# A change to a kernel

A Trainium2 kernel in raw Bass. Each change is traced through the code before it is run; then its result is given, and at the end why.

## The inputs

From the reference program:

~~~python
kernel_name = 'mk_recurrent_d2_jaxref_r8_7746d0'
~~~

The reference program's inputs, by name, type and shape:

~~~text
L0_attn_x: float32 [16, 256, 128]
L0_attn_Wq: float32 [128, 128]
L0_attn_bq: float32 [128]
L0_attn_Wk: float32 [128, 128]
L0_attn_bk: float32 [128]
L0_attn_Wv: float32 [128, 128]
L0_attn_bv: float32 [128]
L0_attn_Wo: float32 [128, 128]
L0_attn_bo: float32 [128]
L0_attn_rel_bias: float32 [16, 257]
L0_ffn_W1: float32 [8, 128, 512]
L0_ffn_b1: float32 [8, 512]
L0_ffn_W2: float32 [8, 512, 128]
L0_ffn_b2: float32 [8, 128]
L0_ffn_gate_W: float32 [128, 8]
L0_ffn_shared_W: float32 [128, 128]
L0_ffn_shared_b: float32 [128]
L0_ffn_gamma: float32 [128]
L0_ffn_beta: float32 [128]
L1_attn_norm_weight: float32 [128]
L1_attn_w_qkv: float32 [384, 128]
L1_attn_temperature: float32 [8, 1, 1]
L1_attn_w_out: float32 [128, 128]
L1_ffn_rW1: float32 [128, 256]
L1_ffn_rb1: float32 [256]
L1_ffn_rW2: float32 [256, 4]
L1_ffn_rb2: float32 [4]
L1_ffn_We1: float32 [4, 128, 512]
L1_ffn_be1: float32 [4, 512]
L1_ffn_We2: float32 [4, 512, 128]
L1_ffn_be2: float32 [4, 128]
~~~

## The kernel

This version passes the check below. Parts that the changes do not touch are left out, as marked.

~~~python
import concourse.bass as bass
from concourse import mybir
from contextlib import ExitStack
NB, S, D = 16, 256, 128
P = 128
T = NB * S // P
H0, DK = 16, 8
MAXREL = 128
NREL = 2 * MAXREL + 1
E0, E1, HID = 8, 4, 512
HC = HID // P
# ... lines 12 to 17 stand in the diff
TOK = NB * S
EROWS = 4
NOWHERE = 1e6
def tiles_for(experts):
    n = (TOK * TOPK - experts) // TS + experts
    return -(-n // NWB) * NWB
NJ0, NJ1 = tiles_for(E0), tiles_for(E1)
# ... lines 25 to 28 left out
TERMS = sum(n for _, _, n in RUNS)
STK = (TERMS + 1) * DK
STORES = 2 * len(RUNS)
HALF = P // 2
BW = S + P
# ... lines 34 to 37 left out
QSCALE = float(DK) ** -0.5
OFF = -1e30
class Steps:
    def __init__(self, eng, sem):
        self.eng, self.sem, self.base, self.k, self.it, self.per = eng, sem, 0, 0, None, 0
    def did(self, ins):
        self.k += 1
        return ins.then_inc(self.sem, 1)
    def sync(self):
        at = self.base + self.k
        self.eng.wait_ge(self.sem, at if self.it is None else self.it * self.per + at)
# ... lines 49 to 56 left out
def staged(eng, stages):
    head = 2 * -(-max(lag for _, lag in stages) // 2)
# ... lines 59 to 64 left out
    with eng.Fori(0, (NB - head) // 2) as it:
        for v in range(2):
            for stage, lag in stages:
                at = head + v - lag
                stage(it * 2 + at, at % 2, it + at // 2)
    for i in range(NB, NB + max(lag for _, lag in stages)):
        peeled(i)
def some(ap, at, n):
    return ap[:, at:at + n] if isinstance(at, int) else ap[:, bass.ds(at, n)]
def one(ap, at):
    return ap[:, at, :] if isinstance(at, int) else ap[:, bass.ds(at, 1), :].rearrange("p o d -> p (o d)")
def over(ap, n):
    return bass.AP(tensor=ap.tensor, offset=ap.offset, ap=list(ap.ap) + [[0, n]])
def mid(ap, n):
    a = list(ap.ap)
    return bass.AP(tensor=ap.tensor, offset=ap.offset, ap=[a[0], [0, n]] + a[1:])
def build(nc, x, wpack, vectors, shb, relb, wcat0, wcat1, out):
    fp32, bf16, i32, u32 = mybir.dt.float32, mybir.dt.bfloat16, mybir.dt.int32, mybir.dt.uint32
    ALU, ACT, AX = mybir.AluOpType, mybir.ActivationFunctionType, mybir.AxisListType
    ext_dram = nc.dram_tensor("ext_dram", [2, H0, EXT], fp32, kind="Internal").ap()
# ... lines 85 to 87 left out
    ctx = ExitStack()
    with ctx:
        def sb(name, shape, dt=fp32):
            return ctx.enter_context(nc.sbuf_tensor(name, shape, dt))
        def sem(name):
            return ctx.enter_context(nc.semaphore(name))
# ... lines 94 to 102 left out
        biasT = sb("biasT", [P, H0, BW])
        biasA = sb("biasA", [P, H0, BW], bf16)
        packed = sb("packed", [P, WPACK])
        at = 0
        parts = []
        for n in PACK:
            parts.append(packed[:, at:at + n])
            at += n
# ... lines 111 to 117 left out
        ext_sb = sb("ext_sb", [H0, EXT])
        extr_sb = sb("extr_sb", [H0, EXT])
# ... lines 120 to 122 left out
        identb = sb("identb", [P, P], bf16)
# ... lines 124 to 153 left out
        work = sb("work", [P, 13312])
        def carve():
            at = [0]
            def take(n, dt=fp32):
                words = n if dt == fp32 else n // 2
                a = work[:, at[0]:at[0] + words]
                at[0] += words
                assert at[0] <= 13312, at
                return a if dt == fp32 else a.bitcast(dt)
# ... lines 163 to 180 stand in the diff
        wb = [take(WROW) for _ in range(NWB)]
        xg = [take(2 * XW).rearrange("p (s w) -> p s w", s=2) for _ in range(2)]
        hb = [take(HC * TS).rearrange("p (c s) -> p c s", c=HC) for _ in range(2)]
        yb = [take(2 * D).rearrange("p (s d) -> p s d", s=2) for _ in range(2)]
        yid = [take(2).bitcast(i32) for _ in range(NWB)]
        yw = [take(2) for _ in range(NWB)]
        take = carve()
        cc = [take(D) for _ in range(2)]
        uu = take(NB * D).rearrange("p (b o) -> p b o", b=NB)
        pr = [take(2 * D) for _ in range(2)]
        x2 = [take(2 * D).rearrange("p (j d) -> p j d", j=2) for _ in range(2)]
        x2T = [take(2 * P) for _ in range(2)]
        nsq = take(2 * NB).rearrange("p (b k) -> p b k", b=NB)
        rin = take(2 * NB).rearrange("p (b k) -> p b k", b=NB)
        nt1, nt2 = take(2 * NB), take(2 * NB)
        gk = [take(D) for _ in range(2)]
        gm = [take(D) for _ in range(2)]
        at1 = [take(D) for _ in range(2)]
        an = [take(D) for _ in range(2)]
        ms = [take(D) for _ in range(2)]
        ps_ = [take(D) for _ in range(2)]
# ... lines 202 to 215 stand in the diff
        block = ctx.enter_context(nc.Block())
        def phase_sems(phase, l, names):
            return {n: sem(f"{phase}{l}_{n}") for n in names}
        PRE = ["xs", "xs_saved", "T", "xT", "gs", "lg"]
        pre = [phase_sems("pre", 0, PRE + ["sh", "shg", "qkv", "qkf", "v", "split", "pieces", "stored0", "stored1"]),
               phase_sems("pre", 1, PRE + ["rh1", "rhs"])]
        ROU = ["lgx", "exped", "A", "cum", "routed", "scattered"]
# ... lines 223 to 228 left out
        s_out, s_x2 = sem("out_stored"), sem("x_back")
        A0 = phase_sems("attend", 0, ["init", "stk00", "stk01", "stk10", "stk11", "v_sb", "A", "Ared", "mT", "nmT", "M0", "M1", "B", "S", "E", "PV", "oTs",
                                      "To", "on", "Tn", "onT", "wo", "s", "s2"])
        A1 = phase_sems("attend", 1, ["x2", "C", "Cs", "U", "pr", "nn", "nns",
                            "x2b", "T", "x2T", "G", "gk", "GT", "gm", "mx", "exp", "rs", "an", "M", "Ms", "Pm", "Ps", "F", "s"])
# ... lines 234 to 236 left out
        def _(sp):
# ... lines 238 to 241 left out
            for dst, src in ((packed[:, :], wpack), (vec[:, :], vectors.partition_broadcast(P)),
                             (shb_sb[:, :], shb.unsqueeze(0))):
                sp.dma_start(dst, src).then_inc(s_w, 16)
# ... lines 245 to 248 left out
            sp.dma_start(strip, bass.AP(tensor=ext_dram.tensor, offset=0, ap=[[1, P], [EXT, H0], [1, BW]])
# ... lines 250 to 258 left out
            with sp.Fori(0, NB // 2) as it:
                for u in range(2):
                    b = it * 2 + u
                    sp.wait_ge(pre[0]["pieces"], b + 1)
                    for i in range(2):
                        r = 0
                        for qp, kp, n in RUNS:
                            dst = stk_dram[i, bass.ds(b * D, D), r:r + n, :]
                            src = pieces[u][:, kp:kp + n, S:2 * S] if i else bass.AP(
                                tensor=pieces[u].tensor, offset=pieces[u].offset + qp * 2 * S,
                                ap=[list(pieces[u].ap)[0], [0, n], [1, S]])
                            sp.dma_start(dst, src).then_inc(pre[0][f"stored{u}"], 16)
                            r += n
            sp.dma_start(biasT[:, :, :], bass.AP(tensor=ext_dram.tensor, offset=H0 * EXT, ap=[[1, P], [EXT, H0], [1, BW]])
# ... lines 273 to 279 stand in the diff
                    rows = slice(e * HALF, e * HALF + STK)
                    ts = slice(g * 4, g * 4 + 4)
                    def src(i):
# ... lines 283 to 289 stand in the diff
                    sp.dma_start(qst[u][e * HALF + STK - 1:e * HALF + STK, g * 4:g * 4 + 4, :],
                                 nmaxT[g][e:H0 // 2:2, :]).then_inc(A0[f"M{g}"], 16)
            for b in range(2):
                for g in range(2):
                    load_stacks(b, b, g)
            store_empty(0)
            place_maxima(0, 0, 0)
            with sp.Fori(0, NB // 2 - 1) as it:
# ... lines 298 to 307 stand in the diff
            place_maxima(NB - 1, 1, 1)
            store_empty(1)
            for l, nj in enumerate((NJ0, NJ1)):
                m = moe[l]
                xgv = xg_dram[l].rearrange("(j s p) w -> j p s w", s=2, p=P)
                wcat = (wcat0, wcat1)[l]
                def load(j, v):
# ... lines 315 to 317 left out
                    src = xgv[j] if isinstance(j, int) else xgv[bass.ds(j, 1)].rearrange("o p s w -> p (o s) w")
                    sp.dma_start(xg[u], src).then_inc(m[f"xg{u}"], 16)
                    sp.wait_ge(m["y"], j + 1)
                    at = widx[0:1, j:j + 1] if isinstance(j, int) else widx[0:1, bass.ds(j, 1)]
                    row = sp.value_load(at, min_val=0, max_val=((E0, E1)[l] - 1) * P)
                    sp.dma_start(wb[v], wcat[bass.ds(row, P), :]).then_inc(m[f"W{v}"], 16)
# ... lines 324 to 330 stand in the diff
                sp.wait_ge(m["stored0"], 16 * nj)
                sp.wait_ge(m["stored1"], 16 * nj)
                yv = yg_dram[l][0:TOPK * TOK, :].rearrange("(k t p) d -> p k t d", k=TOPK, p=P)
                for q in range(4):
                    for k in range(TOPK):
                        sp.dma_start(yy[:, k, q * 8:q * 8 + 8, :], yv[:, k, q * 8:q * 8 + 8, :]).then_inc(com[l][f"g{q}"], 16)
# ... lines 337 to 342 left out
        def _(pool):
# ... lines 344 to 376 left out
            g.tensor_copy(identb[:, :], ident[:, :]).then_inc(s_c, 1)
            def save(l):
                m = pre[l]
                with pool.Fori(0, NB // 2) as it:
                    for u in range(2):
                        b = it * 2 + u
                        pool.wait_ge(m["xs"], b + 1)
                        g.tensor_copy(xn_sb[l][:, bass.ds(b * 2, 2), 0:D], xs[u][:, :, :]).then_inc(m["xs_saved"], 1)
            def route_and_scatter(l):
# ... lines 386 to 388 left out
                for k in range(TOPK):
                    st.did(g.tensor_scalar(xn_sb[l][:, :, D], tokf[:, :], float(k * TOK), None, ALU.add))
                    st.link(g.tensor_copy(xn_sb[l][:, :, D + 1], wk[k][:, :]))
                    for t in range(T):
                        g.indirect_dma_start(
                            out=xg_dram[l], out_offset=bass.IndirectOffsetOnAxis(ap=sloti[k][:, t:t + 1].bitcast(u32), axis=0),
                            in_=xn_sb[l][:, t, :], in_offset=None).then_inc(rou[l]["scattered"], 16)
                    pool.wait_ge(rou[l]["scattered"], 16 * T * (k + 1))
            def store_outputs(l, nj):
                m = moe[l]
                with pool.Fori(0, nj // NWB) as it:
                    for v in range(NWB):
                        j, u = it * NWB + v, v % 2
                        outputs = pool.to_reg(j + 5)
                        pool.wait_ge(m["ids"], 3 + v)
                        pool.wait_ge(m["y"], outputs)
                        for s_ in range(2):
                            g.indirect_dma_start(
                                out=yg_dram[l], out_offset=bass.IndirectOffsetOnAxis(ap=yid[v][:, s_:s_ + 1].bitcast(u32), axis=0),
                                in_=yb[u][:, s_, :], in_offset=None).then_inc(m[f"stored{u}"], 16)
# ... lines 409 to 416 stand in the diff
            route_and_scatter(1)
            store_outputs(1, NJ1)
        @block.tensor
        def _(pe):
            mm, tr = nc.tensor.matmul, nc.tensor.transpose
            pe.wait_ge(s_c, 10)
            pe.wait_ge(s_w, 16 * NW)
            def pre_pe(l):
                m = pre[l]
                def transposes(b, u, turn):
                    pe.wait_ge(m["xs"], b + 1)
                    pe.wait_ge(m["xT"], b + 1)
                    tr(bank[u][:, 0:P], xs[u][:, 0, :], ident[:, :])
                    tr(bank[u][:, P:2 * P], xs[u][:, 1, :], ident[:, :]).then_inc(m["T"], 1)
                def project(b, u, turn):
                    pe.wait_ge(m["xT"], b + 3)
                    pe.wait_ge(m["qkf"], b + 1)
                    for i in range(2):
                        last = mm(bank[6 + u][:, i * S:(i + 1) * S], wqk_sb[:, i * D:(i + 1) * D], xT[u][:, :],
                                  start=True, stop=True)
                    last.then_inc(m["qkv"], 1)
# ... lines 438 to 440 left out
                    for j in range(2):
                        mm(bank[2 + u][:, S + j * D:S + (j + 1) * D], xT[u][:, j * P:(j + 1) * P], wv_sb[:, :],
                           start=True, stop=True)
                        mm(bank[2 + u][:, j * E0:(j + 1) * E0], xT[u][:, j * P:(j + 1) * P], gate_sb[:, :],
                           start=True, stop=True)
                        o = bank[4 + u][:, j * D:(j + 1) * D]
                        mm(o, xT[u][:, j * P:(j + 1) * P], shw_sb[:, :], start=True, stop=False)
                        last = mm(o, ones[0:1, :], shb_sb[:, :], start=False, stop=True)
                    last.then_inc(m["gs"], 1)
                def router_hidden(b, u, turn):
                    pe.wait_ge(m["xT"], b + 3)
                    pe.wait_ge(m["rhs"], b + 1)
                    for c in range(2):
                        last = mm(bank[4 + u][:, c * S:(c + 1) * S], rw1_sb[:, c * P:(c + 1) * P], xT[u][:, :],
                                  start=True, stop=True)
                    last.then_inc(m["rh1"], 1)
                def router_logits(b, u, turn):
                    pe.wait_ge(m["rhs"], b + 3)
                    pe.wait_ge(m["lg"], b + 1)
                    for j in range(2):
                        for c in range(2):
                            last = mm(bank[2 + u][:, j * E1:(j + 1) * E1], rh[u][:, c, j * P:(j + 1) * P],
                                      rw2_sb[:, c, :], start=(c == 0), stop=(c == 1))
                    last.then_inc(m["gs"], 1)
# ... lines 465 to 467 left out
                    staged(pe, [(transposes, 1), (router_hidden, 2), (router_logits, 3)])
            def route_pe(l, ne):
                pe.wait_ge(rou[l]["A"], 1)
                pe.wait_ge(pre[l]["lg"], 2 + NB)
                mm(bank[0][:, 0:T * ne], below[:, :], rt[3][:, 0:T * ne], start=True, stop=True)
                mm(bank[1][:, 0:T * ne], ones[:, :], rt[3][:, 0:T * ne], start=True, stop=True).then_inc(rou[l]["cum"], 1)
# ... lines 474 to 517 stand in the diff
                last.then_inc(a["To"], 1)
            def transpose_back(b):
                pe.wait_ge(a["on"], b * 2 + 2)
                for q in range(2):
                    last = tr(PX[:, q * P:(q + 1) * P], on[:, q, :], ident[:, :])
                last.then_inc(a["Tn"], 1)
            def project_out(b):
                pe.wait_ge(a["onT"], b + 1)
# ... lines 526 to 566 stand in the diff
            project_out(NB - 1)
            def experts(l, nj):
                m = moe[l]
                XT, HP, YP = bank[0:2], (bank[2:4], bank[4:6]), bank[6:8]
                def transposes(j, u, half):
                    pe.wait_ge(m[f"xg{u}"], half * 16 + 16)
                    pe.wait_ge(m["xT"], j + 1)
                    tr(XT[u][:, 0:P], xg[u][:, 0, 0:D], ident[:, :])
                    tr(XT[u][:, P:2 * P], xg[u][:, 1, 0:D], ident[:, :]).then_inc(m["T"], 1)
                def up(j, v, fourth):
# ... lines 577 to 580 left out
                    for c in range(HC):
                        last = mm(HP[u][c // 2][:, (c % 2) * TS:(c % 2 + 1) * TS], wb[v][:, c * P:(c + 1) * P], xT[u][:, :],
                                  start=True, stop=True)
                        if c % 2:
                            last.then_inc(m["up"], 1)
                def down(j, v):
# ... lines 587 to 589 left out
                    for s_ in range(2):
                        for c in range(HC):
                            last = mm(YP[u][:, s_ * D:(s_ + 1) * D], hb[u][:, c, s_ * P:(s_ + 1) * P],
                                      wb[v][:, HID + c * D:HID + (c + 1) * D], start=(c == 0), stop=(c == HC - 1))
                    last.then_inc(m["down"], 1)
# ... lines 595 to 616 left out
            a = A1
            pe.wait_ge(s_wf, 1)
            def gram(b, u, turn):
                pe.wait_ge(a["x2"], b + 1)
                pe.wait_ge(a["Cs"], b + 1)
                for j in range(2):
                    last = mm(bank[u][:, 0:D], x2[u][:, j, :], x2[u][:, j, :], start=(j == 0), stop=(j == 1))
                last.then_inc(a["C"], 1)
            def gram_times_weights(b, u, turn):
                pe.wait_ge(a["Cs"], b + 3)
                pe.wait_ge(a["pr"], b + 1)
                mm(bank[2 + u][:, 0:2 * D], cc[u], wqk1_sb[:, :], start=True, stop=True).then_inc(a["U"], 1)
            def norms(b, u, turn):
                pe.wait_ge(a["pr"], b + 3)
                pe.wait_ge(a["nns"], b + 1)
                for k in range(2):
                    last = mm(bank[4 + u][:, k:k + 1], pr[u][:, k * D:(k + 1) * D], ones[:, 0:1], start=True, stop=True)
                last.then_inc(a["nn"], 1)
            staged(pe, [(gram, 1), (gram_times_weights, 2), (norms, 3)])
            pe.wait_ge(a["nns"], NB + 2)
            def similarity(b, u, turn):
                pe.wait_ge(a["gk"], b + 1)
                mm(bank[2 + u][:, 0:D], wqk1_sb[:, D:2 * D], one(uu, b), start=True, stop=True).then_inc(a["G"], 1)
            def transpose_similarity(b, u, turn):
                pe.wait_ge(a["gk"], b + 3)
                pe.wait_ge(a["gm"], b + 1)
                tr(bank[4 + u][:, 0:P], gk[u], ident[:, :]).then_inc(a["GT"], 1)
            def weights_times_out(b, u, turn):
                pe.wait_ge(a["an"], b + 3)
                pe.wait_ge(a["Ms"], b + 1)
                mm(bank[6][:, 0:D], an[u], wo1_sb[:, :], start=True, stop=True).then_inc(a["M"], 1)
            def times_values(b, u, turn):
                pe.wait_ge(a["Ms"], b + 2)
                pe.wait_ge(a["Ps"], b + 1)
                mm(bank[1][:, 0:D], wv1_sb[:, :], ms[u], start=True, stop=True).then_inc(a["Pm"], 1)
            def transpose_rows(b, u, turn):
                pe.wait_ge(a["x2b"], b + 1)
                pe.wait_ge(a["x2T"], b + 2)
                tr(bank[0][:, 0:P], x2[u][:, 0, :], ident[:, :])
                tr(bank[0][:, P:2 * P], x2[u][:, 1, :], ident[:, :]).then_inc(a["T"], 1)
            def rows_times_all(b, u, turn):
# ... lines 658 to 660 left out
                for j in range(2):
                    last = mm(bank[7][:, j * D:(j + 1) * D], x2T[u][:, j * P:(j + 1) * P], ps_[u], start=True, stop=True)
                last.then_inc(a["F"], 1)
            staged(pe, [(similarity, 0), (transpose_similarity, 1), (weights_times_out, 3), (transpose_rows, 4),
                        (times_values, 4), (rows_times_all, 5)])
            experts(1, NJ1)
        @block.scalar
        def _(act):
            A = nc.scalar.activation
            act.sem_inc(pre[0]["xT"], 2)
# ... lines 671 to 678 stand in the diff
                act.sem_inc(A1[n], c)
            act.wait_ge(s_w, 16 * NW)
            A(et_c, temp_c, ACT.Exp).then_inc(s_act, 1)
            act.wait_ge(s_wf, 1)
            def pre_act(l):
                m = pre[l]
                def transposed(b, u, turn):
                    act.wait_ge(m["T"], b + 1)
                    act.wait_ge(m["gs"], b + 1)
                    A(xT[u][:, :], bank[u][:, 0:2 * P], ACT.Copy).then_inc(m["xT"], 1)
                def projected(b, u, turn):
                    act.wait_ge(m["qkv"], b + 1)
                    act.wait_ge(m["split"], b * 3 + 2)
                    A(qkf[u][:, 0:S], bank[6 + u][:, 0:S], ACT.Identity, scale=QSCALE, bias=bqs_c)
                    A(qkf[u][:, S:2 * S], bank[6 + u][:, S:2 * S], ACT.Identity, bias=bk_c).then_inc(m["qkf"], 1)
                    act.wait_ge(m["gs"], b + 3)
                    A(some(sh_sb, b * 2, 2), bank[4 + u][:, 0:2 * D].rearrange("p (j d) -> p j d", j=2), ACT.Copy
                      ).then_inc(m["sh"], 1)
                def hidden(b, u, turn):
                    act.wait_ge(m["rh1"], b + 3)
                    act.wait_ge(m["gs"], b + 1)
                    A(rh[u][:, 0, :], bank[4 + u][:, 0:S], ACT.Gelu, bias=rb1_sb[:, 0:1])
                    A(rh[u][:, 1, :], bank[4 + u][:, S:2 * S], ACT.Gelu, bias=rb1_sb[:, 1:2]).then_inc(m["rhs"], 1)
                if l == 0:
                    staged(act, [(transposed, 1), (projected, 2)])
                    act.wait_ge(s_strip, 16)
                    A(biasA[:, :, :], bass.AP(tensor=strip.tensor, offset=strip.offset + BW - 1,
                                              ap=[list(strip.ap)[0], [BW, H0], [-1, BW]]), ACT.Copy).then_inc(s_ba, 1)
                    act.wait_ge(m["sh"], NB + 2)
                    A(sh_sb, sh_sb, ACT.Gelu).then_inc(m["shg"], 1)
                else:
                    staged(act, [(hidden, 2)])
            def route_act(l, ne):
                act.wait_ge(rou[l]["lgx"], 1)
                A(rt[0][:, 0:T * ne], rt[0][:, 0:T * ne], ACT.Exp).then_inc(rou[l]["exped"], 1)
# ... lines 714 to 753 stand in the diff
            act.wait_ge(pre[0]["v"], NB + 2)
            fetch_values(0, 0)
            copy_maxima(0, 0)
            attend_act(0, 0, first=True)
            with act.Fori(0, NB // 2 - 1) as it:
                attend_act(it * 2 + 1, 1)
                attend_act(it * 2 + 2, 0)
            attend_act(NB - 1, 1, ahead=False)
            copy_group(NB - 1, 3)
            add_value_bias(NB - 1)
            def experts(l, nj):
                m = moe[l]
                with act.Fori(0, nj // NWB) as it:
                    for v in range(NWB):
# ... lines 768 to 770 left out
                        for c in range(HC):
# ... lines 772 to 774 left out
                            A(hb[u][:, c, :], bank[2 + 2 * u + c // 2][:, (c % 2) * TS:(c % 2 + 1) * TS], ACT.Gelu,
                              bias=wb[v][:, bc:bc + 1]).then_inc(m["gelu"], 1)
            def silus(l):
                for q in range(4):
                    act.wait_ge(com[l]["z"], q + 1)
                    A(yy[:, 0, q * 8:q * 8 + 8, :], yy[:, 0, q * 8:q * 8 + 8, :], ACT.Silu).then_inc(com[l]["silu"], 1)
            experts(0, NJ0)
            act.wait_ge(com[0]["stats"], 1)
            for t in range(8, T):
                ins = A(yy[:, 0, t, :], yy[:, 0, t, :], ACT.Identity, scale=rstd[:, t:t + 1], bias=var[:, t:t + 1])
# ... lines 785 to 789 left out
            a = A1
            def copy_gram(b, u, turn):
                act.wait_ge(a["C"], b + 3)
                act.wait_ge(a["U"], b + 1)
                A(cc[u], bank[u][:, 0:D], ACT.Copy).then_inc(a["Cs"], 1)
            staged(act, [(copy_gram, 1)])
            def exponents(b, u, turn):
                act.wait_ge(a["mx"], b + 1)
                act.wait_ge(a["an"], b + 1)
                A(at1[u], gm[u], ACT.Exp, bias=nm1[u], accum_out=sm1[u]).then_inc(a["exp"], 1)
            def copy_product(b, u, turn):
                act.wait_ge(a["M"], b + 3)
                act.wait_ge(a["Pm"], b + 1)
                A(ms[u], bank[6][:, 0:D], ACT.Copy).then_inc(a["Ms"], 1)
            def copy_rows(b, u, turn):
                act.wait_ge(a["T"], b + 3)
                act.wait_ge(a["F"], b + 1)
                A(x2T[u], bank[0][:, 0:2 * P], ACT.Copy).then_inc(a["x2T"], 1)
            def scale_product(b, u, turn):
                act.wait_ge(a["Pm"], b + 3)
                A(ps_[u], bank[1][:, 0:D], ACT.Copy, scale=nw_c).then_inc(a["Ps"], 1)
# ... lines 811 to 814 left out
        def _(dve):
            V = nc.vector
            st = Steps(dve, s_dve)
            for m in pre:
                dve.sem_inc(m["lg"], 2)
                dve.sem_inc(m["gs"], 2)
            dve.sem_inc(pre[0]["v"], 2)
            dve.sem_inc(pre[0]["split"], 6)
            for u in range(2):
# ... lines 824 to 831 stand in the diff
            for n, c in (("pr", 2), ("nns", 2), ("gk", 2), ("gm", 2), ("s", 1), ("U", 2), ("F", 2), ("C", 2), ("nn", 2),
                         ("GT", 2), ("exp", 2), ("M", 2), ("an", 2), ("Pm", 2), ("T", 2)):
                dve.sem_inc(A1[n], c)
            def rsqrt(y, v, t1, t2, shape_i=None):
                yi, vi = y.bitcast(i32), v.bitcast(i32)
                st.link(V.tensor_scalar(t1.bitcast(i32), vi, 1, None, ALU.logical_shift_right))
                st.link(V.tensor_scalar(yi, t1.bitcast(i32), -1.0, float(0x5f3759df), ALU.mult, ALU.add))
                for _ in range(3):
# ... lines 840 to 843 left out
            def take_stats(src, q):
                for t in range(q * 8, q * 8 + 8):
                    st.did(V.bn_stats(stats[:, t, :], src(t)))
# ... lines 847 to 859 left out
            def pre_dve(l, ne):
                m = pre[l]
                src = (x_sb, xres)[l]
                def normalise(b, u, turn):
                    if not isinstance(b, int) or b >= 2:
                        dve.wait_ge(m["T"], b - 1)
                        dve.wait_ge(m["xs_saved"], b - 1)
                    for j in range(2):
                        t = b * 2 + j
                        last = V.tensor_scalar(xs[u][:, j, :], one(src, t), some(mean, t, 1), some(rstd, t, 1),
                                               ALU.subtract, ALU.mult)
                    last.then_inc(m["xs"], 1)
                def transposed(b, u, turn):
# ... lines 873 to 875 left out
                def split(b, u, turn):
                    dve.wait_ge(m["qkf"], b + 3)
                    dve.wait_ge(m[f"stored{u}"], turn * (STORES * 16) + STORES * 16)
                    hi, mi, lo = (pieces[u][:, c, :] for c in range(3))
                    V.tensor_copy(hi, qkf[u]).then_inc(m["split"], 1)
                    dve.wait_ge(m["split"], b * 3 + 7)
                    V.tensor_tensor(qkr, qkf[u], hi, ALU.subtract).then_inc(m["split"], 1)
                    dve.wait_ge(m["split"], b * 3 + 8)
                    V.tensor_copy(mi, qkr).then_inc(m["split"], 1)
                    dve.wait_ge(m["split"], b * 3 + 9)
                    V.tensor_tensor(lo, qkr, mi, ALU.subtract).then_inc(m["pieces"], 1)
                def logits(b, u, turn):
# ... lines 888 to 900 left out
            def route(l, ne, nj, wcat_rows=P):
# ... lines 902 to 915 left out
                for k in range(TOPK):
                    src = logit if k == 0 else e1
# ... lines 918 to 923 left out
                    st.link(V.tensor_tensor(e2, src, over(tmpa[:, :], ne), ALU.is_equal))
# ... lines 925 to 929 left out
                V.tensor_tensor(rt[3][:, 0:n], hot[0][:, 0:n], hot[1][:, 0:n], ALU.add).then_inc(r["A"], 1)
# ... lines 931 to 944 left out
                first = et_(rt[1])[:, :, 0]
                cnt, tend, tmp, off = (e[:, 0:ne] for e in ecnt)
                st.link(V.tensor_tensor(cnt, et_(rt[0])[:, :, T - 1], first, ALU.subtract))
# ... lines 948 to 952 left out
                st.link(V.scalar_tensor_tensor(off, tmp, float(TS), first, ALU.mult, ALU.subtract))
# ... lines 954 to 966 left out
            V.tensor_copy(ext_sb[:, 0:lo], ext_sb[:, lo:lo + 1].broadcast_to([H0, lo])).then_inc(s_edge, 1)
            V.tensor_copy(ext_sb[:, hi:EXT], ext_sb[:, hi - 1:hi].broadcast_to([H0, EXT - hi])).then_inc(s_edge, 1)
            dve.wait_ge(s_edge, 2)
            es = ext_sb[:, :]
            V.tensor_copy(extr_sb[:, :], bass.AP(tensor=es.tensor, offset=es.offset + EXT - 1, ap=[list(es.ap)[0], [-1, EXT]])
# ... lines 972 to 978 left out
            V.tensor_scalar(wqk1_sb[:, :], wqk1_sb[:, :], nw_c, None, ALU.mult).then_inc(s_wf, 1)
            pre_dve(0, E0)
            dve.wait_ge(s_c, 10)
            dve.wait_ge(pre[0]["sh"], NB + 2)
            for i in (4, 5):
                V.memset(bank[i][:, :], 0.0).then_inc(A0["init"], 1)
# ... lines 985 to 1007 stand in the diff
                V.tensor_tensor(on[:, q, :].rearrange("p (h d) -> p h d", d=DK), o[:, :, 0:DK],
                                over(rden[:, q, :], DK), ALU.mult).then_inc(a["on"], 1)
            def keep_result(b):
                dve.wait_ge(a["wo"], b + 1)
                dst = s_sb[:, 2 * b:2 * b + 2, :] if isinstance(b, int) else s_sb[:, bass.ds(b * 2, 2), :]
# ... lines 1013 to 1028 stand in the diff
                attend_dve(it * 2 + 2)
            attend_dve(NB - 1, ahead=False)
            for q in range(2):
                normalise_outputs(NB - 1, q)
            keep_result(NB - 1)
            def experts(l, nj):
                m = moe[l]
                def copy_rows(j, v, half):
# ... lines 1037 to 1040 left out
                    if not isinstance(j, int) or j >= NWB:
                        dve.wait_ge(m[f"stored{u}"], half * 32 - 32)
                    V.tensor_tensor(yid[v], xg[u][:, :, D], spare[:, j * 2:j * 2 + 2] if isinstance(j, int) else
                                    spare[:, bass.ds(j * 2, 2)], ALU.min)
                    V.tensor_copy(yw[v], xg[u][:, :, D + 1]).then_inc(m["ids"], 1)
                def outputs(j, v, half):
                    u = v % 2
                    dve.wait_ge(m["down"], j + 3)
                    if not isinstance(j, int) or j >= 2:
# ... lines 1050 to 1093 left out
            for q in range(4):
                z, r_, s_ = (b_[:, q * 8:q * 8 + 8, :] for b_ in (yy[:, 0], xres, s_sb))
# ... lines 1096 to 1106 left out
            a = A1
# ... lines 1108 to 1110 left out
            def scale_rows(b, u, name, used):
                dve.wait_ge(a[used], b + 1)
                for j in range(2):
                    t = b * 2 + j
                    last = V.tensor_scalar(x2[u][:, j, :], one(xn1, t)[:, 0:D] if isinstance(t, int) else
                                           xn1[:, bass.ds(t, 1), 0:D].rearrange("p o d -> p (o d)"),
                                           some(rrms, t, 1), None, ALU.mult)
                last.then_inc(a[name], 1)
            def products(b, u, turn):
# ... lines 1120 to 1123 left out
            def keep_norms(b, u, turn):
                dve.wait_ge(a["nn"], b + 3)
                V.tensor_copy(one(nsq, b), bank[4 + u][:, 0:2]).then_inc(a["nns"], 1)
            staged(dve, [(lambda b, u, turn: scale_rows(b, u, "x2", "C"), 0), (products, 2), (keep_norms, 3)])
# ... lines 1128 to 1132 left out
            def inverse_norm(b, k):
                return rin[:, b, k:k + 1] if isinstance(b, int) else rin[:, bass.ds(b, 1), k]
            def scale_by_keys(b, u, turn):
# ... lines 1136 to 1138 left out
            def scale_by_queries(b, u, turn):
# ... lines 1140 to 1145 left out
            def normalise_weights(b, u, turn):
# ... lines 1147 to 1149 left out
                dve.wait_ge(a["M"], b + 1)
                V.tensor_scalar(an[u], at1[u], rs1[u], None, ALU.mult).then_inc(a["an"], 1)
            def keep_result1(b, u, turn):
# ... lines 1153 to 1155 left out
            staged(dve, [(scale_by_keys, 0), (scale_by_queries, 1), (normalise_weights, 2),
                         (lambda b, u, turn: scale_rows(b, u, "x2b", "T"), 3), (keep_result1, 5)])
# ... lines 1158 to 1160 left out
            for q in range(4):
                z, r_, s_ = (b_[:, q * 8:q * 8 + 8, :] for b_ in (yy[:, 0], xres, s_sb))
# ... lines 1163 to 1203 left out
~~~

## The check

Each version is built for the chip and then run in the instruction-level simulator with its race detector on. The run must end, and the outputs must be finite and agree with the reference within bounds. A version can fail by a data race, a semaphore race, a deadlock, NaN or inf, wrong values, a read of memory that it has not written, or a refusal by the build. The simulator fills memory that was never written with NaN and refuses most reads of bytes that still belong to an earlier tile.

## Change 1, to the kernel above

~~~diff
--- before.py
+++ after.py
@@ -12,6 +12,7 @@
 H1, DH1 = 8, 16
 TS = 256
 TOPK = 2
+NPAIR = H0 // 2
 NSC = 4
 NWB = 4
 XW = D + 2
@@ -163,18 +164,17 @@
             return take
         take = carve()
         qst = [take(H0 // 2 * S, bf16).rearrange("p (t s) -> p t s", s=S) for _ in range(2)]
-        kst = [take(H0 * S, bf16).rearrange("p (t e s) -> p t e s", e=2, s=S) for _ in range(2)]
+        kst = [take(H0 // 2 * S, bf16).rearrange("p (t s) -> p t s", s=S) for _ in range(2)]
         strip = work[:, 0:H0 * BW].rearrange("p (h u) -> p h u", h=H0)
         vaug = [take(2 * H0 * (DK + 1)).rearrange("p (k h c) -> p k h c", k=2, h=H0) for _ in range(2)]
         nmax = take(2 * H0, bf16).rearrange("p (q h) -> p q h", q=2)
         nmaxT = [take(S, bf16) for _ in range(2)]
-        scores = [take(2 * S) for _ in range(NSC)]
-        probs = [take(2 * S) for _ in range(NSC)]
+        scores = [take(4 * S) for _ in range(NSC)]
         oT = take(4 * S).rearrange("p (g s) -> p g s", g=4)
         on = take(2 * D).rearrange("p (q d) -> p q d", q=2)
         onT = take(2 * P)
         rden = take(2 * H0).rearrange("p (q h) -> p q h", q=2)
-        qkf, qkr = scores[0:2], scores[2]
+        qkf, qkr = [s[:, 0:2 * S] for s in scores[0:2]], scores[2][:, 0:2 * S]
         pieces = [yyf[:, TOK + u * 3 * S:TOK + (u + 1) * 3 * S].bitcast(bf16).rearrange("p (c s) -> p c s", c=3)
                   for u in range(2)]
         take = carve()
@@ -202,14 +202,15 @@
         nm1 = [take(1) for _ in range(2)]
         sm1 = [take(1) for _ in range(2)]
         rs1 = [take(1) for _ in range(2)]
-        bank = [ctx.enter_context(nc.psum_tensor(f"bank{i}", [P, 512], fp32)) for i in range(8)]
+        wide = [ctx.enter_context(nc.psum_tensor(f"wide{i}", [P, 1024], fp32)) for i in range(4)]
+        bank = [wide[i // 2][:, i % 2 * 512:(i % 2 + 1) * 512] for i in range(8)]
         bq_c, bk_c, bv_c, nw_c, temp_c = (cols[:, i:i + 1] for i in range(5))
         bqs_c, et_c = (more[:, i:i + 1] for i in range(2))
         s_x = [sem(f"x{q}_loaded") for q in range(4)]
         s_w, s_wf = sem("weights_loaded"), sem("weights_folded")
         s_c, s_cc = sem("constants_made"), sem("constant_steps")
         s_relb, s_edge, s_extd, s_strip = sem("relb_loaded"), sem("edges_filled"), sem("ext_stored"), sem("strip_loaded")
-        s_bt, s_ba, s_stk0 = sem("biasT_loaded"), sem("biasA_made"), sem("stacks_zeroed")
+        s_bt, s_ba = sem("biasT_loaded"), sem("biasA_made")
         s_zero, s_fill = sem("zero_made"), sem("last_rows_stored")
         s_xgz = [sem(f"xg{l}_emptied") for l in range(2)]
         s_dve, s_pool, s_act = sem("dve_steps"), sem("pool_steps"), sem("act_steps")
@@ -273,7 +274,7 @@
                          ).then_inc(s_bt, 16)
             for u in range(2):
                 sp.wait_ge(pre[0][f"stored{u}"], (NB // 2 + 1) * STORES * 16)
-            sp.wait_ge(s_stk0, 1)
+            sp.wait_ge(s_ba, 1)
             sp.wait_ge(s_fill, 32)
             def load_stacks(b, u, g):
                 for e in range(2):
@@ -283,7 +284,7 @@
                         heads = stk_dram[i, b * D:b * D + D] if isinstance(b, int) else stk_dram[i, bass.ds(b * D, D)]
                         return heads.rearrange("(t e d) r s -> (d r) t e s", e=2, d=DK)[:, ts, e, :]
                     sp.dma_start(qst[u][rows, ts, :], src(0)).then_inc(A0[f"stk{u}{g}"], 16)
-                    sp.dma_start(kst[u][rows, ts, e, :], src(1)).then_inc(A0[f"stk{u}{g}"], 16)
+                    sp.dma_start(kst[u][rows, ts, :], src(1)).then_inc(A0[f"stk{u}{g}"], 16)
             def place_maxima(n, u, g):
                 sp.wait_ge(A0["nmT"], n * 2 + (g + 1))
                 for e in range(2):
@@ -298,10 +299,10 @@
                 for u in range(2):
                     b = it * 2 + u
                     place_maxima(b, u, 1)
-                    sp.wait_ge(A0["B"], b * 16 + (32 + 8))
+                    sp.wait_ge(A0["B"], b * NPAIR + NPAIR // 2)
                     load_stacks(b + 2, u, 0)
                     place_maxima(b + 1, 1 - u, 0)
-                    sp.wait_ge(A0["B"], b * 16 + (32 + 16))
+                    sp.wait_ge(A0["B"], b * NPAIR + NPAIR)
                     load_stacks(b + 2, u, 1)
             place_maxima(NB - 2, 0, 1)
             place_maxima(NB - 1, 1, 0)
@@ -324,7 +325,7 @@
                 sp.wait_ge(rou[l]["scattered"], 16 * TOPK * T)
                 if l == 0:
                     sp.dma_start(xres, xv).then_inc(s_x2, 16)
-                sp.wait_ge((A0, A1)[l]["s"], NB + (2, 1)[l])
+                sp.wait_ge((A0, A1)[l]["s"], NB + 1)
                 with sp.Fori(0, nj // NWB) as it:
                     for v in range(NWB):
                         load(it * NWB + v, v)
@@ -409,8 +410,6 @@
             for u in range(2):
                 g.memset(vaug[u], 1.0).then_inc(A0["init"], 1)
             save(0)
-            pool.wait_ge(s_ba, 1)
-            g.memset(work[:, 0:H0 * BW], 0.0).then_inc(s_stk0, 1)
             route_and_scatter(0)
             store_outputs(0, NJ0)
             save(1)
@@ -474,44 +473,58 @@
             pre_pe(0)
             route_pe(0, E0)
             a = A0
-            PA, PB, PO, PX, PY = bank[0:2], bank[2:4], bank[4:6], bank[6], bank[7]
-            PXh = PX[:, :].bitcast(bf16)
-            def max_scores(n, u, pair, i):
-                t, qt = i // 2, i % 2
-                o = PA[i % 2]
-                if i % 8 == 0:
-                    pe.wait_ge(a[f"stk{u}{i // 8}"], pair * 64 + 64)
-                pe.wait_ge(a["Ared"], n * 16 + (i + 1))
-                mm(o[:, :], qst[u][:, t, qt * P:(qt + 1) * P], kst[u][:, t, :, :], start=True, stop=False)
-                v = P * (1 - qt)
-                mm(o[:, :], identb[:, :], biasA[:, 2 * t:2 * t + 2, v:v + S], start=False, stop=True).then_inc(a["A"], 1)
+            PA, PB, PO, PM, PX, PY = wide[0], wide[1], bank[4], bank[5], bank[6], bank[7]
+            PMh = PM.bitcast(bf16)
+            def pair_rows(e):
+                return slice(e * HALF, e * HALF + STK)
+            def max_scores(n, u, turn, t):
+                if t % 4 == 0:
+                    pe.wait_ge(a[f"stk{u}{t // 4}"], turn * 64 + 64)
+                if not isinstance(n, int) or n or t:
+                    pe.wait_ge(a["Ared"], n * NPAIR + t)
+                for e in range(2):
+                    b_ = biasA[:, 2 * t + e, :]
+                    mm(PA[:, e * 2 * S:(e + 1) * 2 * S], identb[:, :],
+                       bass.AP(tensor=b_.tensor, offset=b_.offset, ap=[list(b_.ap)[0], [P, 2], [1, S]]),
+                       start=True, stop=False)
+                for c in range(2):
+                    qt = 1 - c
+                    for e in range(2):
+                        last = mm(PA[:, (2 * e + c) * S:(2 * e + c + 1) * S], qst[u][pair_rows(e), t, qt * P:(qt + 1) * P],
+                                  kst[u][pair_rows(e), t, :], start=False, stop=c == 1)
+                last.then_inc(a["A"], 1)
             def transpose_maxima(n, g):
-                pe.wait_ge(a["Ared"], n * 16 + (8 * g + 10))
+                pe.wait_ge(a["Ared"], n * NPAIR + (4 * g + 4))
+                if not isinstance(n, int) or n or g:
+                    pe.wait_ge(a["nmT"], n * 2 + g)
                 for q in range(2):
-                    last = tr(PXh[0:H0 // 2, q * P:(q + 1) * P], nmax[:, q, 8 * g:8 * g + 8], identb[:, :])
+                    last = tr(PMh[0:H0 // 2, q * P:(q + 1) * P], nmax[:, 1 - q, 8 * g:8 * g + 8], identb[:, :])
                 last.then_inc(a["mT"], 1)
-            def exp_scores(b, u, h):
-                o = PB[h % 2]
-                if h % 8 == 0:
-                    pe.wait_ge(a[f"M{h // 8}"], b * 32 + 32)
-                pe.wait_ge(a["S"], b * 16 + (h + 1))
+            def exp_scores(b, u, t):
+                if t % 4 == 0:
+                    pe.wait_ge(a[f"M{t // 4}"], b * 32 + 32)
+                if not isinstance(b, int) or b or t:
+                    pe.wait_ge(a["S"], b * NPAIR + t)
                 for k in range(2):
-                    last = mm(o[:, k * S:(k + 1) * S], kst[u][:, h // 2, h % 2, k * P:(k + 1) * P], qst[u][:, h // 2, :],
-                              start=True, stop=True)
+                    for e in range(2):
+                        last = mm(PB[:, (2 * e + k) * S:(2 * e + k + 1) * S], kst[u][pair_rows(e), t, k * P:(k + 1) * P],
+                                  qst[u][pair_rows(e), t, :], start=True, stop=True)
                 last.then_inc(a["B"], 1)
-            def weigh_values(b, u, h):
-                gr, i = h // 4, h % 4
-                pe.wait_ge(a["E"], b * 16 + (h + 1 + NSC))
-                if h == 0:
+            def weigh_values(b, u, gr):
+                pe.wait_ge(a["E"], b * NPAIR + (2 * gr + 2))
+                if gr == 0:
                     pe.wait_ge(a["v_sb"], b + 1)
-                if i == 0:
-                    pe.wait_ge(a["oTs"], b * 4 + (gr + 1))
+                if not isinstance(b, int) or b or gr:
+                    pe.wait_ge(a["oTs"], b * 4 + gr)
                 for k in range(2):
-                    last = mm(PO[gr % 2][32 * i:32 * i + DK + 1, 0:S], vaug[u][:, k, h, :], probs[h % NSC][:, k * S:(k + 1) * S],
-                              start=(k == 0), stop=(k == 1))
+                    for i in range(4):
+                        sc = scores[(2 * gr + i // 2) % NSC]
+                        at = (2 * (i % 2) + k) * S
+                        last = mm(PO[32 * i:32 * i + DK + 1, 0:S], vaug[u][:, k, 4 * gr + i, :], sc[:, at:at + S],
+                                  start=(k == 0), stop=(k == 1))
                 last.then_inc(a["PV"], 1)
             def transpose_outputs(b, q):
-                pe.wait_ge(a["oTs"], b * 4 + 6)
+                pe.wait_ge(a["oTs"], b * 4 + 4)
                 pe.wait_ge(a["s"], b + 1)
                 for gr in range(4):
                     last = tr(bank[6 + q][:, gr * P:(gr + 1) * P], oT[:, gr, q * P:(q + 1) * P], ident[:, :])
@@ -526,41 +539,37 @@
                 for q in range(2):
                     last = mm(PY[:, q * D:(q + 1) * D], onT[:, q * P:(q + 1) * P], wo_sb[:, :], start=True, stop=True)
                 last.then_inc(a["wo"], 1)
-            def attend(b, u, pair, first=False, ahead=True):
-                for h in range(H0):
-                    exp_scores(b, u, h)
+            def attend(b, u, turn, first=False, ahead=True):
+                for t in range(NPAIR):
+                    exp_scores(b, u, t)
                     if ahead:
-                        max_scores(b + 1, 1 - u, pair, h)
-                    if h > 1:
-                        weigh_values(b, u, h - 2)
-                    elif not first:
-                        weigh_values(b - 1, 1 - u, H0 - 2 + h)
-                    if h == 1:
+                        max_scores(b + 1, 1 - u, turn, t)
+                    if t == 0 and not first:
+                        weigh_values(b - 1, 1 - u, 3)
+                    elif t in (2, 4, 6):
+                        weigh_values(b, u, t // 2 - 1)
+                    if t == 0:
                         transpose_maxima(b, 1)
-                    elif h in (5, 6) and not first:
-                        pe.wait_ge(a["nmT"], b * 2 + 2)
-                        transpose_outputs(b - 1, h - 5)
-                    elif h == 8 and not first:
+                    elif t in (2, 3) and not first:
+                        transpose_outputs(b - 1, t - 2)
+                    elif t == 5 and not first:
                         transpose_back(b - 1)
-                    elif h == 12 and not first:
+                    elif t == 7 and not first:
                         project_out(b - 1)
-                    elif h == 10 and ahead:
-                        if not first:
-                            pe.wait_ge(a["onT"], b)
+                    if t == 5 and ahead:
                         transpose_maxima(b + 1, 0)
             pe.wait_ge(s_ba, 1)
             pe.wait_ge(a["init"], 4)
             pe.wait_ge(rou[0]["routed"], 1)
-            for i in range(H0):
-                max_scores(0, 0, 0, i)
+            for t in range(NPAIR):
+                max_scores(0, 0, 0, t)
             transpose_maxima(0, 0)
             attend(0, 0, 0, first=True)
             with pe.Fori(0, NB // 2 - 1) as it:
                 attend(it * 2 + 1, 1, it + 1)
                 attend(it * 2 + 2, 0, it + 1)
             attend(NB - 1, 1, 0, ahead=False)
-            for h in (H0 - 2, H0 - 1):
-                weigh_values(NB - 1, 1, h)
+            weigh_values(NB - 1, 1, 3)
             for q in range(2):
                 transpose_outputs(NB - 1, q)
             transpose_back(NB - 1)
@@ -671,8 +680,6 @@
             act.sem_inc(pre[0]["sh"], 2)
             act.sem_inc(pre[0]["qkf"], 2)
             act.sem_inc(pre[1]["rhs"], 2)
-            for n, c in (("E", NSC), ("oTs", 2)):
-                act.sem_inc(A0[n], c)
             for m in moe:
                 act.sem_inc(m["gelu"], 8)
             for n, c in (("Cs", 2), ("x2T", 2), ("Ms", 1), ("Ps", 1)):
@@ -714,40 +721,40 @@
             pre_act(0)
             route_act(0, E0)
             a = A0
-            PO, PX = bank[4:6], bank[6]
+            PO, PM, PX = bank[4], bank[5], bank[6]
             def fetch_values(n, u):
-                act.wait_ge(a["PV"], n * 16 + 16)
+                if not isinstance(n, int) or n >= 2:
+                    act.wait_ge(a["PV"], n * 4 - 4)
                 src = vall[:, 2 * n:2 * n + 2, :] if isinstance(n, int) else vall[:, bass.ds(n * 2, 2), :]
                 A(vaug[u][:, :, :, 0:DK], src.rearrange("p k (h d) -> p k h d", d=DK), ACT.Copy).then_inc(a["v_sb"], 1)
             def copy_maxima(n, g):
-                act.wait_ge(a["mT"], n * 2 + (g + 3))
+                act.wait_ge(a["mT"], n * 2 + (g + 1))
                 if not isinstance(n, int) or n:
                     act.wait_ge(a[f"M{g}"], n * 32)
-                A(nmaxT[g][0:H0 // 2, :], PX[:, :].bitcast(bf16)[0:H0 // 2, 0:S], ACT.Copy).then_inc(a["nmT"], 1)
+                A(nmaxT[g][0:H0 // 2, :], PM.bitcast(bf16)[0:H0 // 2, 0:S], ACT.Copy).then_inc(a["nmT"], 1)
             def copy_group(b, gr, first=False):
-                act.wait_ge(a["PV"], b * 16 + (4 * gr + 36))
+                act.wait_ge(a["PV"], b * 4 + (gr + 1))
                 if not first:
-                    act.wait_ge(a["To"], b * 2)
-                A(oT[:, gr, :], PO[gr % 2][:, 0:S], ACT.Copy).then_inc(a["oTs"], 1)
+                    act.wait_ge(a["To"], b * 2 + 2)
+                A(oT[:, gr, :], PO[:, 0:S], ACT.Copy).then_inc(a["oTs"], 1)
             def add_value_bias(b):
                 act.wait_ge(a["Tn"], b + 1)
                 A(onT, PX[:, 0:2 * P], ACT.Identity, bias=bv_c).then_inc(a["onT"], 1)
             def attend_act(b, u, first=False, ahead=True):
-                for h in range(H0):
-                    act.wait_ge(a["S"], b * 16 + (h + 3))
-                    act.wait_ge(a["PV"], b * 16 + (h + 33 - NSC))
-                    A(probs[h % NSC], scores[h % NSC], ACT.Exp).then_inc(a["E"], 1)
-                    if h == 2:
+                for t in range(NPAIR):
+                    act.wait_ge(a["S"], b * NPAIR + (t + 1))
+                    A(scores[t % NSC], scores[t % NSC], ACT.Exp).then_inc(a["E"], 1)
+                    if t == 0 and not first:
+                        copy_group(b - 1, 3)
+                    elif t == 1:
                         copy_maxima(b, 1)
-                    elif h == 3 and not first:
-                        copy_group(b - 1, 3)
-                    elif h == 4 and ahead:
+                    elif t == 2 and ahead:
                         fetch_values(b + 1, 1 - u)
-                    elif h % 4 == 3 and h > 3:
-                        copy_group(b, h // 4 - 1, first)
-                    elif h == 9 and not first:
+                    elif t in (3, 5, 7):
+                        copy_group(b, t // 2 - 1, first)
+                    elif t == 6 and not first:
                         add_value_bias(b - 1)
-                    elif h == 12 and ahead:
+                    if t == 6 and ahead:
                         copy_maxima(b + 1, 0)
             act.wait_ge(s_c, 10)
             act.wait_ge(a["init"], 4)
@@ -824,8 +831,8 @@
                 dve.sem_inc(pre[0][f"stored{u}"], STORES * 16)
             dve.sem_inc(pre[1]["rh1"], 2)
             dve.sem_inc(pre[1]["xT"], 2)
-            for n, c in (("s", 2), ("Ared", 2), ("S", 2), ("B", 32), ("PV", 32), ("mT", 2)):
-                dve.sem_inc(A0[n], c)
+            dve.sem_inc(A0["s"], 1)
+            dve.sem_inc(A0["To"], 2)
             for m in moe:
                 for n, c in (("xT", 2), ("y", 4), ("ids", 2), ("T", 2), ("up", 4), ("down", 2)):
                     dve.sem_inc(m[n], c)
@@ -985,23 +992,25 @@
             route(0, E0, NJ0)
             a = A0
             dve.wait_ge(s_bt, 16)
-            def reduce_maxima(n, i):
-                t, qt = i // 2, i % 2
-                dve.wait_ge(a["A"], n * 16 + (i + 1))
-                if i % 8 == 0:
-                    dve.wait_ge(a["mT"], n * 2 + (i // 8 + 1))
-                V.tensor_reduce(nmax[:, qt, 2 * t:2 * t + 2], bank[i % 2][:, :].rearrange("p (h k) -> p h k", h=2),
+            def reduce_maxima(n, t):
+                dve.wait_ge(a["A"], n * NPAIR + (t + 1))
+                if t % 4 == 0 and (not isinstance(n, int) or n):
+                    dve.wait_ge(a["mT"], n * 2 + (t // 4 - 1))
+                V.tensor_reduce(nmax[:, :, 2 * t:2 * t + 2].rearrange("p c e -> p e c"),
+                                wide[0][:, :].rearrange("p (e c k) -> p e c k", e=2, c=2),
                                 AX.X, ALU.max, negate=True).then_inc(a["Ared"], 1)
-            def add_bias(b, h):
-                dve.wait_ge(a["B"], b * 16 + (h + 33))
-                dve.wait_ge(a["E"], b * 16 + (h + 1))
-                bt = biasT[:, h, :]
-                V.tensor_tensor(scores[h % NSC].rearrange("p (j q) -> p j q", j=2),
-                                bank[2 + h % 2][:, :].rearrange("p (j q) -> p j q", j=2),
-                                bass.AP(tensor=bt.tensor, offset=bt.offset + S - 1, ap=[list(bt.ap)[0], [P, 2], [-1, S]]),
+            def add_bias(b, t):
+                dve.wait_ge(a["B"], b * NPAIR + (t + 1))
+                if not isinstance(b, int) or b or t >= NSC:
+                    dve.wait_ge(a["PV"], b * 4 + (t // 2 - 1))
+                bt = biasT[:, 2 * t, :]
+                V.tensor_tensor(scores[t % NSC].rearrange("p (e j q) -> p e j q", e=2, j=2),
+                                wide[1][:, :].rearrange("p (e j q) -> p e j q", e=2, j=2),
+                                bass.AP(tensor=bt.tensor, offset=bt.offset + S - 1,
+                                        ap=[list(bt.ap)[0], [BW, 2], [P, 2], [-1, S]]),
                                 ALU.add).then_inc(a["S"], 1)
             def normalise_outputs(b, q):
-                dve.wait_ge(a["To"], b * 2 + (q + 1))
+                dve.wait_ge(a["To"], b * 2 + (q + 3))
                 o = bank[6 + q][:, :].rearrange("p (h c) -> p h c", c=32)
                 V.reciprocal(rden[:, q, :], o[:, :, DK]).then_inc(a["s2"], 1)
                 dve.wait_ge(a["s2"], b * 2 + (q + 1))
@@ -1013,16 +1022,16 @@
                 V.tensor_tensor(dst, bank[7][:, 0:2 * D].rearrange("p (q d) -> p q d", q=2), mid(bo_bc[:, :], 2),
                                 ALU.add).then_inc(a["s"], 1)
             def attend_dve(b, first=False, ahead=True):
-                for h in range(H0):
-                    add_bias(b, h)
+                for t in range(NPAIR):
+                    add_bias(b, t)
                     if ahead:
-                        reduce_maxima(b + 1, h)
-                    if h in (6, 7) and not first:
-                        normalise_outputs(b - 1, h - 6)
-                    elif h == 13 and not first:
+                        reduce_maxima(b + 1, t)
+                    if t in (3, 4) and not first:
+                        normalise_outputs(b - 1, t - 3)
+                    elif t == 7 and not first:
                         keep_result(b - 1)
-            for i in range(H0):
-                reduce_maxima(0, i)
+            for t in range(NPAIR):
+                reduce_maxima(0, t)
             attend_dve(0, first=True)
             with dve.Fori(0, NB // 2 - 1) as it:
                 attend_dve(it * 2 + 1)
~~~

### Trace

1. Hunks in order.
   - NPAIR = 8 is added.
   - In the work carve, kst is halved, probs is dropped, scores doubles to 4*S, and qkf/qkr become slices of it.
   - PSUM becomes four two-bank tiles, with bank[i] as views of them.
   - s_stk0 is removed; SP now waits on s_ba.
   - SP's kst DMA loses its e index.
   - SP's B thresholds become per pair.
   - SP's wait on "s" becomes NB + 1.
   - Pool loses its wait on s_ba and the memset of work[:, 0:H0*BW].
   - PE works by head pair on wide[0], wide[1], bank 4 and bank 5.
   - Act exponentiates scores in place and recounts its waits.
   - DVE's initial increments shrink, and its reduce and bias add cover a pair.

2. The carve, in fp32 words per partition (S=256, H0=16, BW = S + P = 384).
   - Before: each qst is 8*256 bf16, 1024 words, so two take 2048. Each kst is 16*256 bf16, 2048 words, so two take 4096. vaug therefore started at 6144.
   - strip is `work[:, 0:H0 * BW]`, 16*384 = 6144 words, so it covered exactly qst and kst.
   - After: each kst is `take(H0 // 2 * S, bf16)`, 1024 words. qst occupies 0..2048 and kst 2048..4096.
   - vaug (288 words each) is 4096..4672, nmax 4672..4688, the two nmaxT 4688..4944.
   - scores[0] is 4944..5968 and scores[1] is 5968..6992.
   - The total of this carve does not grow: kst saves 2048 words, and scores plus probs was 4096 as scores is now.

3. Does strip still overlay only dead buffers? Its line is unchanged, so it still spans words 0..6144. That range now holds both vaug, nmax, nmaxT, all of scores[0] and the first 176 words of scores[1].

   The question is which of these are live while strip is. qkf is `s[:, 0:2 * S]` of scores[0:2], that is words 4944..5456 and 5968..6480. qkf[0] lies wholly inside strip, and qkf[1] shares 5968..6144 with it.

4. Lifetime of strip.
   - SP issues `sp.dma_start(strip, ...)` before its Fori over pieces.
   - Act reads it in `A(biasA[:, :, :], bass.AP(tensor=strip.tensor, ...` after `staged(act, [(transposed, 1), (projected, 2)])`, behind `act.wait_ge(s_strip, 16)`.
   - Inside that staged loop, projected writes `A(qkf[u][:, 0:S], ...)` for all 16 values of b. These writes come first in Act's order, and the printed wait on s_strip comes only afterwards.

   First trip, b=0: Act waits on qkv ≥ 1 and split ≥ 2 (split starts at 6). Neither depends on the strip DMA. DVE's split waits on stored0 at turn 0, a value given by its own sem_inc. So the write to qkf[0] and the DMA's write of words 4944..5456 are unordered.

   Middle trip, b=8: split needs SP stores that were issued after the strip DMA.

   Last trip, b=15: it writes qkf[1], words 5968..6144 of strip included, ahead of the biasA read. If the DMA landed earlier, biasA is made from query/key data in those heads. If it landed mid-loop, DVE's reads of qkf in split are corrupted.

5. Is vaug hit too? Pool runs `g.memset(vaug[u], 1.0).then_inc(A0["init"], 1)` before save(0). It writes 4096..4672, also inside strip. The printed waits on "init" are Act's and PE's, at the start of attention. Printed lines show no edge between this memset and the strip DMA. A DMA landing later would also destroy the ones column at index DK. Lines 250 to 258 of SP are left out, but a wait on SP after issue would not hold back Act's first qkf write.

6. The removed memset of work. Does attention read unwritten rows? Operands are now `pair_rows(e)`, rows e*64 to e*64+STK. load_stacks and place_maxima write inside that span, and s_fill covers the last rows of kst as far as the left-out lines show. SP's `sp.wait_ge(s_ba, 1)` orders the strip read before the stack loads, so this place is covered.

7. PSUM groups in max_scores. The bias matmul with start=True covers 512 columns, one bank, for each e. The products follow with start=False on the same bank, at columns (2e+c)*S. Row tiles of e=0 and e=1 go to different banks of wide[0], and in exp_scores to different banks of wide[1], which is what the Trainium skill's PSUM page asks of different row tiles. In weigh_values, each i starts its own quadrant of bank 4, so one `first_mm` does not clear another's bits.

8. Counters, by hand.
   - Ared: max_scores waits for n*8+t, so all earlier reductions of the one tile are done.
   - S: exp_scores waits for b*8+t, the previous add finished.
   - PV: add_bias at t=0, b=1 waits for 3; groups 0..2 of b=0 are done, and slots 0 and 1 were last read by group 2. At t=2 it waits for 4, which covers group 3 on slots 2 and 3.
   - E: weigh_values gr=3 waits for b*8+8, both pairs exponentiated.
   - B: SP waits for 8b+4 before refilling group 0 of slot u, after pairs 0..3 have been read.
   - oTs: transpose_outputs waits for 4b+4; copy_group(b, 3) runs at t=0 of the next trip, ahead of PE's t=2.
   - To: it starts at 2, so copy_group's b*2+2 passes for b=0 and later needs the transposes of b-1; normalise_outputs' q+3 matches.
   - "s": it starts at 1 and ends at 17 = NB+1.

   No cycle shows at these points.

9. Operands: the biasT pattern is [partition, 2, 2, S], and the reduce input is four-dimensional over two banks of wide[0]. DVE takes only one PSUM tensor in each. None of these explains a refusal.

10. Weighing. The attention schedule holds in the traced places. The fault is in the layout: shrinking kst pulls vaug and qkf under strip, whose extent stayed at 6144 words. Act's qkf writes of the first trips and Pool's vaug memset have no order with the strip DMA, on any schedule. Wrong biasA values would follow in a plain run, but the race detector should report the unordered writes first. The forecast is a data race in SBUF.

Verdict before the run: it fails with a data race (chance of passing: 4 in 100).

### Result

The version failed with a data race.

~~~text
RaceCondition: Single-core race (core 0)
WRITE(work) without proper synchronization with prior op WRITE(work) which is Pool instruction #29, but this WRITE is only synchronized with Pool instructions through #4. The current op is SDMA packets on HWDGE queue of SP (qSPDynamicHW) engines 0,1,2,3,4,5,6,7,8,9,10,11,12,13,14,15 (#10 on engine 0).
Prior Instruction I-669 :  PL Memset out=[dt.float32@work_set+4096:[[13312, 128], [1, 288]]] mode=Const constant=1065353216  update:S[attend0_init]++1
Current Instruction I-64 :  SP DMACopy wait:S[ext_stored]>=32 out=[dt.float32@work_set:[[13312, 128], [384, 16], [1, 384]]] in=[dt.float32@ext_dram_set:[[1, 128], [511, 16], [1, 384]]] queue=qSPDynamicHW mode=Copy oob_is_err=True cce_op=AluOpType.bypass single_packet=False ant_dge_precooked=True  update:S[strip_loaded]+=16
~~~

## Trying a fix

Step 5 found it: Pool memset I-669 writes `vaug[0]` at `work_set+4096`, 288 words, inside the range of strip DMA I-64, synchronized with Pool only through #4. Words 4096..6144 need padding, which also moves step 4's `qkf` clear of `strip` and needs no new wait.

~~~diff
--- before.py
+++ after.py
@@ -166,4 +166,5 @@
         qst = [take(H0 // 2 * S, bf16).rearrange("p (t s) -> p t s", s=S) for _ in range(2)]
         kst = [take(H0 // 2 * S, bf16).rearrange("p (t s) -> p t s", s=S) for _ in range(2)]
+        take(H0 * (BW - S))
         strip = work[:, 0:H0 * BW].rearrange("p (h u) -> p h u", h=H0)
         vaug = [take(2 * H0 * (DK + 1)).rearrange("p (k h c) -> p k h c", k=2, h=H0) for _ in range(2)]
~~~

The pad is 16 * 128 = 2048 words, so `vaug` starts at 6144 and `scores` at 6992, as before the change. `strip` then covers only `qst`, `kst` and the pad. The carve ends at 12656 of 13312 words, again the old total. The remaining risk is a fault in the new pair schedule, its PSUM groups or its counts, which the early race hid; recounted by hand, those hold. Chance of passing: 84 in 100.

The patched version passed the check.

The pass confirms that 2048 words of padding cure the race, though the patched version was not run on a chip. The patch adds no wait. It gives up the space that halving `kst` freed, but not the pair schedule. `on`, `onT` and `rden`, first written in attention, could fill 544 of those words, untested. The pass does not test separately whether Act's `qkf` writes raced, nor prove each hunk alone.

## Why change 1 failed

The rule comes from `strip = work[:, 0:H0 * BW]`: a buffer under this fixed extent needs its uses ordered either before the DMA that writes strip or after the read of strip that makes `biasA`; contents that must last into attention, as vaug's ones must, need the second. In the version before, the same memset and DMA stood, but vaug began exactly where strip ended; address alone protected them.

A chip would be harmed too. The Trainium skill's overview calls unsynchronized access to the same memory a real hazard. A late DMA destroys vaug's ones column, which `fetch_values` never rewrites; a late memset puts 1.0 into strip before biasA is made. Not run on a chip.

The trace in hindsight. The forecast was right. Step 3 decided it, by setting the unchanged extent of strip against the carve recounted in step 2; step 5 names the very memset in the message.

The second fault, Act's qkf writes in step 4, is not named by the message, which reports one pair. It is likely real on the printed lines. In the patched version `scores[0]` starts outside strip, so that fault is gone as well.

Step 6 leaned on left-out lines for `s_fill`, and steps 4 and 5 on the printed waits alone. The pass settles in the simulator the doubts of steps 6 to 9, since the patch leaves those lines as they were.

To carry over. When a carve shrinks a buffer under a hand-placed overlay with a fixed extent, recompute which tenants now fall inside that extent, and check each one's first write for a wait that orders it with the overlay's DMA and its last read.
